# A change to a kernel

A Trainium2 kernel in raw Bass. Each change is traced through the code before it is run; then its result is given, and at the end why.

## The inputs

From the reference program:

~~~python
kernel_name = 'mk_cond_seq_d2_seqx_r4_29cc88'
~~~

The reference program's inputs, by name, type and shape:

~~~text
x: float32 [2, 1024, 288]
cond_1152: float32 [2, 288]
L0_cond_P: float32 [288, 64]
L0_cond_W: float32 [2016, 288]
L0_cond_b: float32 [2016]
L1_cond_qkv_w: float32 [288, 864]
L1_cond_qkv_b: float32 [864]
L1_cond_proj_w: float32 [288, 288]
L1_cond_proj_b: float32 [288]
L1_cond_fc1_w: float32 [288, 1152]
L1_cond_fc1_b: float32 [1152]
L1_cond_fc2_w: float32 [1152, 288]
L1_cond_fc2_b: float32 [288]
L1_cond_ada_w: float32 [288, 1728]
L1_cond_ada_b: float32 [1728]
~~~

## The kernel

This version passes the check below. Parts that the changes do not touch are left out, as marked.

~~~python
from contextlib import ExitStack
import concourse.bass as bass
from concourse import mybir
F32 = mybir.dt.float32
F16 = mybir.dt.float16
ALU = mybir.AluOpType
ACT = mybir.ActivationFunctionType
AX = mybir.AxisListType
B, T, D = 2, 1024, 288
R = 64
H, DH = 16, 18
MLP = 4 * D
P = 128
NT = B * T // P
CH = 512
NCH = B * T // CH
TPC = CH // P
BLK = ((0, 128), (128, 128), (256, 32))
NF = MLP // P
NSKEW = R * (R - 1) // 2
WTILES = 16
WROWS = NSKEW // WTILES
SQUARINGS = 16
FINE = 64.0
EPS = 1e-6
def build(nc, x, c, pmat, wskew, bskew, qkv_w, qkv_b, proj_w, proj_b, fc1_w, fc1_b, fc2_w, fc2_b, ada_w, ada_b, out):
    with ExitStack() as ctx:
        def sb(name, shape, dt=F32):
            return ctx.enter_context(nc.sbuf_tensor(name, shape, dt))
        def sem(name):
            return ctx.enter_context(nc.semaphore(name))
        psum = ctx.enter_context(nc.psum_tensor("psum", [P, 8, 512], F32))
        bank = [psum[:, i, :] for i in range(8)]
        X = sb("X", [P, NT, D])
        big = sb("big", [P, 22528])
        WL = big[0:WROWS, 0:WTILES * D].rearrange("p (t n) -> p t n", t=WTILES)
        o = WTILES * D
        ZT = big[:, 0:T]
        ROT = big[:, T:T + D].bitcast(F16).rearrange("p (s n) -> p s n", s=2)
        ZS = big[:, 5472:5472 + T].bitcast(F16).rearrange("p (s n) -> p s n", s=2)
        AD = big[:, T + D:T + 3 * D].rearrange("p (g n) -> p g n", g=2)
        ADA = big[:, o:o + 18 * D].rearrange("p (b n) -> p b n", b=3)
# ... lines 43 to 46 left out
        SWP = big[:, o:o + 3 * D].rearrange("p (b n) -> p b n", b=3)
        o += 3 * D
        WPG = big[:, WTILES * D:(WTILES + 3) * D].rearrange("p (b n) -> p b n", b=3)
        GATE0 = big[:, 12288:12288 + B * D].rearrange("p (b n) -> p b n", b=B)
        JUNK = big[0:WROWS, o:o + 4 * D].rearrange("p (a n) -> p a n", a=4)
        o += 6 * D
        assert o <= 22528 - 3 * B * T
        XT = big[:, 22528 - 3 * B * T:22528].rearrange("p (b t) -> p b t", b=3)
        stage = sb("stage", [P, 18 * D])
        SWQ = stage[:, 0:9 * D].rearrange("p (b n) -> p b n", b=3)
        SW2 = stage[:, 9 * D:18 * D].rearrange("p (b n) -> p b n", b=NF)
        WQ = sb("WQ", [P, 5, 3 * D], F16)
        WP = sb("WP", [P, B, 5, D], F16)
        W1 = sb("W1", [P, 5, MLP], F16)
        W2 = sb("W2", [P, 2, NF, D], F16)
        GATE = sb("GATE", [P, B, D])
        MOD = sb("MOD", [P, 4, 3, B])
# ... lines 64 to 69 left out
        def part(rows, *dims):
            n = 1
            for d in dims:
                n *= d
            a = scratch[0:rows, used[0]:used[0] + n]
            used[0] += n
            if len(dims) == 2:
                a = a.rearrange("p (a b) -> p a b", a=dims[0])
            if len(dims) == 3:
                a = a.rearrange("p (a b c) -> p a b c", a=dims[0], b=dims[1])
            return a
        VR = part(WROWS, 2, B, WTILES)
        BR = part(WROWS, WTILES)
        ADAB = part(1, 6 * D)
# ... lines 84 to 86 left out
        TWO = part(R, R)
        II = part(P, P)
        PS = part(P, 3, R)
        PT2 = part(P, D)
        CT = part(P, 3, B)
        SC = part(P, 3, 3, B)
        GA = part(P, 2 * R + 2)
        RI = part(P, R + 2)
        SG = part(P, R)
        RHO = part(R, R)
        ROWS = part(P, 4, R + 1)
        CO = part(P, R + 2)
        DJ = part(R, R)
        dg = part(R, 8)
        V2 = part(P, R)
        UP = part(R, B, R)
        NEGI = part(P, R)
        XX = part(P, 2 * R)
        YY = part(P, 2, 2 * R)
# ... lines 106 to 109 left out
        GATEB = scratch[0:1, o:o + 2 * D].rearrange("p (g n) -> p g n", g=2)
        SC32 = scratch[:, o + 2 * D:o + 2 * D + 96].rearrange("p (b n) -> p b n", b=3)
        ST = sb("ST", [P, 2, 8, NT])
        MV = sb("MV", [P, 2, NT, 2])
        BN = sb("BN", [P, 2, 6])
        SELV = sb("SELV", [P, 2 * DH], F16)
        ident16 = sb("ident16", [P, P], F16)
        MX = sb("MX", [P, NCH, 64])
        MRT = sb("MRT", [64, NCH, P], F16)
        RD = sb("RD", [P, 2, 2, 16])
        o = 0
        DX = D + 64
        XN = scratch[:, o:o + 2 * TPC * DX].rearrange("p (a t n) -> p a t n", a=2, t=TPC)
        o += 2 * TPC * DX
        T32 = scratch[:, o:o + 2 * CH].rearrange("p (a n) -> p a n", a=2)
        VG = scratch[:, 0:4 * CH].rearrange("p (a c g d) -> p a c g d", a=2, c=2, g=16)
        o += 2 * CH
        OT = [scratch[:, o + a_ * 5 * CH // 2:o + a_ * 5 * CH // 2 + CH] for a_ in range(2)]
        HT = scratch[:, o:o + 5 * CH].bitcast(F16).rearrange("p (a s n) -> p a s n", a=2, s=5)
        o += 5 * CH
        HV = scratch[:, o:o + 8 * D].bitcast(F16).rearrange("p (a h c s d) -> p a h c s d", a=4, h=H, c=2, s=2)
        assert o + 8 * D <= 4 * 2112 + 2 * D
        HQ = stage[:, 0:4096].bitcast(F16).rearrange("p (a w h c) -> p a w h c", a=TPC, w=2, h=H)
        TOK = scratch[:, 9312:9320]
        QKT = [big[:, 14336:22528].bitcast(F16).rearrange("p (w c) -> p w c", w=2),
               big[:, 0:8192].bitcast(F16).rearrange("p (w c) -> p w c", w=2)]
        VT = big[:, 8192:12288].bitcast(F16)
        E = big[:, 12288:12288 + 4 * CH].rearrange("p (a c n) -> p a c n", a=2, c=2)
        AO = stage[:, 0:NT * D].rearrange("p (b a e c d) -> p b a e c d", b=B, a=8, e=2, c=8)
        GT = [big[:, 0:NF * CH].bitcast(F16).rearrange("p (s f n) -> p s f n", s=2, f=NF),
              big[:, NF * CH:2 * NF * CH].bitcast(F16).rearrange("p (s f n) -> p s f n", s=2, f=NF)]
        G32 = big[:, 2 * NF * CH:2 * NF * CH + 2 * CH].rearrange("p (a n) -> p a n", a=2)
        YT = big[:, 2 * (NF + 1) * CH:2 * (NF + 1) * CH + 6 * D].rearrange("p (a n) -> p a n", a=6)
        B2ALL = stage[:, NT * D:NT * D + D]
        GB2 = scratch[:, 8704:8704 + B * D].rearrange("p (b n) -> p b n", b=B)
        gd = nc.dram_tensor("gate_rows", [2, B, D], F32, kind="Internal").ap()
        vd = nc.dram_tensor("skew_entries", [B, NSKEW], F32, kind="Internal").ap()
        in_p, in_c, in_w, in_br, in_ada, in_adab = (sem(n) for n in ("in_p", "in_c", "in_w", "in_br", "in_ada", "in_adab"))
        in_b2, x_bias = sem("in_b2"), sem("x_bias")
        gate_out, in_gate = sem("gate_out"), sem("in_gate")
        in_wq, in_wp, in_w1, in_w2 = (sem(n) for n in ("in_wq", "in_wp", "in_w1", "in_w2"))
        in_x = [sem(f"in_x{i}") for i in range(NCH)]
        consts = sem("consts")
        dense = sem("dense")
        pool_step = sem("pool_step")
        ct_clear = sem("ct_clear")
        silu_e = sem("silu_e")
        silu = sem("silu")
        row_psum = sem("row_psum")
        v_sum, v_all, v_out_done, up_clear, up_in = sem("v_sum"), sem("v_all"), sem("v_out_done"), sem("up_clear"), sem("up_in")
        gram = sem("gram")
        state0 = sem("state0")
        piv_row, piv_inv, coef, new = sem("piv_row"), sem("piv_inv"), sem("coef"), sem("new")
        rho_ready, row_ready = sem("rho_ready"), sem("row_ready")
        a_row, a_sign, two_ready = sem("a_row"), sem("a_sign"), sem("two_ready")
        fill_ready, fill_done = sem("fill_ready"), sem("fill_done")
        skew_psum, skew_ready = sem("skew_psum"), sem("skew_ready")
        exp_psum, exp_sb = sem("exp_psum"), sem("exp_sb")
        diag, root, basis = sem("diag"), sem("root"), sem("basis")
        rot_psum, rot_sb, z_split = sem("rot_psum"), sem("rot_sb"), sem("z_split")
        delta_ready, x_rot = sem("delta_ready"), sem("x_rot")
        weights = sem("weights")
        folded = sem("folded")
        mod_part = sem("mod_part")
        bn_s, stats, root2, scales = sem("bn_s"), sem("stats"), sem("root2"), sem("scales")
        ht_ones = sem("ht_ones")
        xn_ready, tr_ready, t32_ready, cast_done, split_done = (
            sem(n) for n in ("xn_ready", "tr_ready", "t32_ready", "cast_done", "split_done"))
        qk_ready, qk_high, qk_low = sem("qk_ready"), sem("qk_high"), sem("qk_low")
        att_const = sem("att_const")
        col_ready, col_done, dve_col_done = sem("col_ready"), sem("col_done"), sem("dve_col_done")
        vcol_ready, vcol_done = sem("vcol_ready"), sem("vcol_done")
        mr_psum, mr_ready = sem("mr_psum"), sem("mr_ready")
        max_in = [sem(f"max_in{i}") for i in range(NCH)]
        mx_ready, mx_used = sem("mx_ready"), sem("mx_used")
        s_ready, exp_done = sem("s_ready"), sem("exp_done")
        vg_psum, vg_ready, pv_ready, o_sum, o_norm = (sem(n) for n in ("vg_psum", "vg_ready", "pv_ready", "o_sum", "o_norm"))
        proj_ready, proj_mul, x_mid = sem("proj_ready"), sem("proj_mul"), sem("x_mid")
        fc1_ready, gelu_sb, g_high, g_low = sem("fc1_ready"), sem("gelu_sb"), sem("g_high"), sem("g_low")
        fc2_ready, y_mul, y_ready = sem("fc2_ready"), sem("y_mul"), sem("y_ready")
        y_out = [sem(f"y_out{i}") for i in range(6)]
        xn_main = sem("xn_main")
        vg_clear, ot_ready, o_turned = sem("vg_clear"), sem("ot_ready"), sem("o_turned")
        PIV = [bank[0], bank[1]]
        SPREAD = [bank[2], bank[5]]
        FILL = [bank[3], bank[4]]
        EXPM = bank[6]
        MISC = bank[7]
        TWOP, BELOW, IIP, ROTP = MISC[R:P, 0:R], MISC[:, 2 * R:3 * R + 2], bank[2][:, 0:2 * R], bank[5]
        UPPER, LOWER = slice(0, R), slice(R, P)
        XB = [bank[2], bank[3], bank[7], bank[4]]
        BRP = SPREAD[1][0:WROWS, D:D + WTILES]
        work = ["P'", (0, 0), (0, 1), (0, 2), (2, 0), (2, 1), (2, 2), (1, 0), (1, 1), (1, 2), (3, 0), (3, 1), (3, 2),
                "ada 0", "ada 1", (0, 3), (1, 3), "mod"]
        A_STEP = {"P'": 3, "ada 0": 1, "mod": 2, "ada 1": 1}
        ZT_AT = 34
        ADA_ROWS = ((0, 1, 3, 4), (2, 5))
        FG = len(work) - 1
        ADA1 = work.index("ada 1")
        XDONE = [work.index((i + 2, 2)) + 1 for i in range(2)]
        pieces = []
        for n, w in enumerate(work):
            pieces += [(n, p_) for p_ in range({"P'": 6, "mod": 3}.get(w, 4 if w[0] == "a" else 6 if w[1] == 3 else 4))]
        last_piece = {n: i for i, (n, _) in enumerate(pieces)}
        ROWS_AT = 4
        PRELUDE, KEEP, SHORT, THIN = 2, 320, 192, 96
        LAG = 2
        EXP_AT = 44
        piece_at, k, short, thin = [], 7, set(range(ROWS_AT, ROWS_AT + 3)), set()
        for n, w in enumerate(work):
            zt = w in ((0, 3), (1, 3))
            each = 1 if zt else A_STEP.get(w, 4)
            if zt:
                k = max(k, ZT_AT)
            mine = [k + i // each for i in range(sum(1 for m, _ in pieces if m == n))]
            (thin if zt else short).update(mine)
            piece_at += mine
            k = mine[-1] + 1
        def skew_now(k):
            n = B * (k - 7) if k < 12 else 5 + k - 7
            return range(n, min(n + (2 if k < 12 else 1), B * WTILES)) if k >= 7 else range(0)
        V_END = 33
        NEXP = 3 + SQUARINGS
        LAST = max(piece_at[-1] + 3, EXP_AT + NEXP + 3, R + 1)
        assert sum(len(skew_now(k)) for k in range(V_END + 1)) == B * WTILES
        assert all(piece_at[last_piece[work.index((i, 3))]] >= V_END for i in range(2))
        TURN1_AT = {2 * NCH: (3, 5, 7), 2 * NCH + 1: (5, 7, 8), 2 * NCH + 2: (3, 5, 7)}
        TURN_AT = ((5, 6, 7), (2, 4, 6), (2, 4, 6), ())
        DELTA_AT = ((4, 5, 6, 7), (1, 3, 5, 7))
        FC2_AT = (2, 4, 6, 8)
        def modulated(n):
            return n if n < NCH else n - NCH
        TRB = [bank[0], bank[1]]
        TR3 = [bank[0], bank[1], bank[4]]
        TR0 = [bank[0], bank[1], bank[7]]
        QB = [bank[7], bank[5], bank[6]]
        MXB, VB, PO = [bank[3], bank[4]], [bank[2], bank[7]], [bank[5], bank[6]]
        SB = [[bank[0], bank[1]], MXB]
        OB = VB
        FB = [bank[2], bank[3], bank[4]]
        YB = [bank[5], bank[6]]
        PARTS = ((0, 0, P), (1, 1, P), (2, 0, P), (3, 1, P), (0, 2, P), (1, 3, P), (4, 4, 98))
        TILES = (0, 2, 1, 3)
        NQ = 3 * TPC
        UB, CB = [bank[2], bank[5]], [bank[6], bank[7]]
        UNITS = 16 * B
        HALF = P // 2
        QSCALE = 8.0
        RANGE = 16.0
        MROW = 16.0
        MASK = (240.0, -60000.0)
        HALVES = 3 * DH
        MROWS = HALVES + 8
        jobs, slots = [], {}
        for pr in range(2 * NCH):
            for k in range(12 if pr < NCH else 8):
                slots.setdefault(6 * pr + 7 + k // 2, []).append(len(jobs))
                jobs.append((pr, k // 4, k % 4))
            for n in (0, 1):
                if pr == (4, 6)[n]:
                    slots.setdefault((36, 48)[n], []).append(len(jobs))
                    jobs.append(("max", n))
        JOB = {j: i for i, j in enumerate(jobs)}
        BY_DVE = [j[0] == 2 * NCH - 1 and i % 2 == 1 for i, j in enumerate(jobs)]
        NDVE = sum(BY_DVE)
        def copied(i):
            return (dve_col_done if BY_DVE[i] else col_done), sum(v == BY_DVE[i] for v in BY_DVE[:i + 1])
        AHEAD = {24 + 3 * s_: s_ for s_ in range(8)}
        LATER = {st: 1 for st in range(8)}
        ROWS_LATER, ROWS_BANK = {4: 2, 8: 3}, {4: VB[0], 8: MXB[0]}
        PAIRED = 10
        DVE_AT = 9
        FILL_AT = {1: CB[1], 2: CB[1], 49: UB[1], 50: UB[1], 51: UB[1], 52: UB[1]}
        EXP_TABLE_AT = 3 * NQ - 1
        NSLOT = 6 * 2 * NCH + 7 + 4
        assert max(slots) < NSLOT
        def unit(gu):
            n, i = divmod(gu, NQ)
            return n, i // 3, TILES[i // 3], i % 3
        def later(st):
            return [8 + sum(LATER.get(i, 0) for i in range(st)) + k for k in range(LATER.get(st, 0))]
        NORMS = [(0, TPC * n, TPC) for n in range(NCH)] + [(1, 0, TPC), (1, TPC, TPC), (1, 8, 8)]
        def operand(s_, c_, w, g, rows):
            b, u = divmod(s_, 16)
            return QKT[b][R * c_:R * c_ + rows, w, P * (4 * u + g):P * (4 * u + g + 1)]
        def small(s_, c_, w, g, e):
            b, u = divmod(s_, 8)
            at = P * (8 * u + g) + HALF * e
            return QKT[b][R * c_:R * c_ + MROWS, w, at:at + HALF]
        def columns(dst, first, q):
            return dst[:, P * first:P * (first + 16)].rearrange("p (v h m) -> p h v m", v=32, h=H)[:, 4 * q:4 * q + 4]
        block = ctx.enter_context(nc.Block())
        @block.sync
        def _(sp):
            for b, (r0, n) in enumerate(BLK):
                sp.dma_start(PS[0:n, b, :], pmat[r0:r0 + n, :]).then_inc(in_p, 16)
            sp.wait_ge(ct_clear, 1)
            for b, (r0, n) in enumerate(BLK):
                sp.dma_start(CT[0:n, b, :], c[:, r0:r0 + n].rearrange("b p -> p b"), allow_slow_non_contiguous=True).then_inc(in_c, 16)
            sp.dma_start(BR, bskew.rearrange("(p t) -> p t", p=WROWS)).then_inc(in_br, 16)
            sp.dma_start(WL, wskew.rearrange("(p t) n -> p t n", p=WROWS)).then_inc(in_w, 16)
            for i in (0, 2, 1, 3):
                b, a = divmod(TPC * i, 8)
                sp.dma_start(X[:, TPC * i:TPC * i + TPC, :], x[b].rearrange("(p a) d -> p a d", a=8)[:, a:a + TPC, :]).then_inc(in_x[i], 16)
            def staged(w, bias, dst, s_):
                sp.dma_start(dst[:, 0:2, :], w[0:2 * P, :].rearrange("(b p) n -> p b n", p=P)).then_inc(s_, 16)
                for g in range(3):
                    sp.dma_start(dst[32 * g:32 * g + 32, 2, :], w[2 * P:D, :]).then_inc(s_, 16)
                for g in range(2):
                    sp.dma_start(dst[96 + g:97 + g, 2, :], bias.rearrange("(a n) -> a n", a=1)).then_inc(s_, 16)
            staged(qkv_w, qkv_b, SWQ, in_wq)
            sp.dma_start(ADAB[:, :], ada_b.rearrange("(a n) -> a n", a=1)).then_inc(in_adab, 16)
            sp.dma_start(GATEB[:, :, :], ada_b.rearrange("(a g v n) -> a g v n", a=1, g=2, v=3)[:, :, 2, :]).then_inc(in_adab, 16)
            for b, (r0, n) in enumerate(BLK):
                sp.dma_start(ADA[0:n, b, :], ada_w[r0:r0 + n, :]).then_inc(in_ada, 16)
            staged(proj_w, proj_b, SWP, in_wp)
            staged(fc1_w, fc1_b, SW1, in_w1)
            sp.dma_start(SW2, fc2_w.rearrange("(b p) n -> p b n", p=P)).then_inc(in_w2, 16)
            sp.wait_ge(v_all, 1)
            sp.dma_start(vd.rearrange("b (p t) -> p b t", p=WROWS), VR[:, 1]).then_inc(v_out_done, 16)
            sp.wait_ge(v_out_done, 16)
            sp.wait_ge(up_clear, 1)
            for i in range(0, R - 1, 2):
                at, rows = i * (2 * R - 1 - i) // 2, min(2, R - 1 - i)
                src = bass.AP(tensor=vd.tensor, offset=vd.offset + at, ap=[[R - 2 - i, rows], [NSKEW, B], [1, R - 1 - i]])
                sp.dma_start(UP[i:i + rows, :, i + 1:R], src, allow_slow_non_contiguous=True).then_inc(up_in, 16)
            sp.wait_ge(weights, 5)
            src = bass.AP(tensor=fc2_b.tensor, offset=fc2_b.offset, ap=[[0, P], [1, D]])
            sp.dma_start(B2ALL, src).then_inc(in_b2, 16)
            sp.wait_ge(fill_done, ADA1 + 1)
            for g in range(2):
                sp.dma_start(gd[g], AD[32 * g:32 * g + B, 1, :]).then_inc(gate_out, 16)
            sp.wait_ge(gate_out, 32)
            for g, dst in ((0, GATE0), (1, GATE)):
                src = bass.AP(tensor=gd.tensor, offset=gd.offset + g * B * D, ap=[[0, P], [1, B * D]])
                sp.dma_start(dst.rearrange("p b n -> p (b n)"), src).then_inc(in_gate, 16)
            def max_row(n):
                if n < 2:
                    sp.wait_ge(*copied(JOB[("max", n)]))
                else:
                    sp.wait_ge(mr_ready, n - 1)
                for c_ in range(2):
                    at = 32 * P * (n % 2)
                    row = QKT[n // 2][R * c_ + MROWS:R * c_ + MROWS + 1, 0, at:at + 32 * P]
                    sp.dma_start(row.rearrange("p (u j) -> p u j", u=32), MRT[32 * c_:32 * c_ + 32, n, :]).then_inc(max_in[n], 16)
            for n in range(NCH):
                max_row(n)
            for t in range(NT):
                sp.wait_ge(y_ready, t + 1)
                sp.dma_start(out[t // 8].rearrange("(p a) d -> p a d", a=8)[:, t % 8, :], YT[:, t % 6, :]).then_inc(y_out[t % 6], 16)
            for j in range(6):
                sp.wait_ge(y_out[j], 16 * len(range(j, NT, 6)))
        @block.gpsimd
        def _(pool):
            steps = [0]
            def chain(ins):
                steps[0] += 1
                ins.then_inc(pool_step, 1)
                pool.wait_ge(pool_step, steps[0])
            pool.memset(CT[:, :, :], 0.0).then_inc(ct_clear, 1)
            chain(pool.memset(ident[:, :], 0.0))
            chain(pool.memset(below[:, :], -1.0))
            chain(pool.memset(GA[LOWER, :], 0.0))
            chain(pool.affine_select(out=ident[:, :], in_=ident[:, :], compare_op=ALU.not_equal, fill=1.0, base=0,
                                     pattern=[[-1, P]], channel_multiplier=1))
            for g in range(2):
                half = below[R * g:R * g + R, :]
                chain(pool.affine_select(out=half, in_=half, compare_op=ALU.is_gt, fill=0.0, base=LAG * g,
                                         pattern=[[-1, R + 2]], channel_multiplier=1))
            chain(pool.memset(SC32[:, :, :], 0.0))
            chain(pool.memset(ones[:, :], 1.0))
            chain(pool.tensor_scalar(TWO, ident[0:R, 0:R], 2.0, None, ALU.mult))
            pool.tensor_copy(GA[UPPER, R:2 * R], ident[0:R, 0:R]).then_inc(consts, 1)
            pool.wait_ge(consts, 1)
            for g in range(2):
                at = slice(R * g, R * g + R)
                chain(pool.tensor_scalar(NEGI[at, :], ident[at, at], -1.0, None, ALU.mult))
            pool.memset(UP[:, :, :], 0.0).then_inc(up_clear, 1)
            for g in range(2):
                for h in range(2):
                    chain(pool.tensor_copy(II[R * g:R * g + R, R * h:R * h + R], ident[R * g:R * g + R, R * g:R * g + R]))
            chain(pool.tensor_copy(order.rearrange("p (v m) -> p v m", v=16), ident.rearrange("p (m v) -> p v m", m=8)))
            for e in range(2):
                chain(pool.tensor_copy(pairs.rearrange("p (h e m) -> p e h m", h=H, e=2)[:, e],
                                       ident[:, P // 2 * e:P // 2 * e + P // 2].rearrange("p (h m) -> p h m", h=H)))
            pool.memset(MOD[:, :, :, :], 0.0).then_inc(consts, 1)
            pool.wait_ge(consts, 2)
            chain(pool.memset(lowrow[:, :], 0.0))
            chain(pool.memset(lowrow[64:P, :], -1.0))
            chain(pool.affine_select(out=lowrow[96:P, :], in_=lowrow[96:P, :], compare_op=ALU.not_equal, fill=0.0, base=0,
                                     pattern=[[0, 1]], channel_multiplier=1))
            for c_ in range(2):
                at = 2 * DH * c_
                chain(pool.tensor_tensor(SELV[:, DH * c_:DH * c_ + DH], ident[:, at:at + DH], ident[:, at + DH:at + 2 * DH], ALU.add))
            for src, dst, n, s_ in ((SWQ, WQ, 3 * D, in_wq), (SW1, W1, MLP, in_w1)):
                pool.wait_ge(s_, 96)
                chain(pool.tensor_scalar(src[:, 0:2, :], src[:, 0:2, :], FINE, None, ALU.mult))
                chain(pool.tensor_copy(dst[:, 0:2, :], src[:, 0:2, :]))
                pool.tensor_tensor(dst[:, 2:4, :], src[:, 0:2, :], dst[:, 0:2, :], ALU.subtract).then_inc(weights, 1)
                r = slice(0, 98)
                chain(pool.tensor_scalar(src[r, 2, :], src[r, 2, :], FINE, None, ALU.mult))
                chain(pool.tensor_copy(dst[r, 4, :], src[r, 2, :]))
                chain(pool.tensor_scalar(dst[r, 4, :], dst[r, 4, :], lowrow[r, :], None, ALU.mult))
                pool.tensor_tensor(dst[r, 4, :], src[r, 2, :], dst[r, 4, :], ALU.add).then_inc(weights, 1)
            pool.wait_ge(in_w2, 16)
            chain(pool.tensor_scalar(SW2, SW2, FINE, None, ALU.mult))
            chain(pool.tensor_copy(W2[:, 0], SW2))
            pool.tensor_tensor(W2[:, 1], SW2, W2[:, 0], ALU.subtract).then_inc(weights, 1)
            chain(pool.tensor_copy(TOK, ident[:, 0:8]))
            for j in range(1, 16):
                chain(pool.tensor_tensor(TOK, TOK, ident[:, 8 * j:8 * j + 8], ALU.add))
            for i in range(TPC):
                hot = TOK.unsqueeze(1).broadcast_to([P, H, 8])
                chain(pool.tensor_scalar(HQ[:, i, 0, :, HALVES:MROWS], hot, MASK[0], None, ALU.mult))
                chain(pool.tensor_scalar(HQ[:, i, 1, :, HALVES:MROWS], hot, -MASK[1], MASK[1], ALU.mult, ALU.add))
                chain(pool.memset(HQ[:, i, 0, :, MROWS:R], 0.0))
# ... lines 426 to 467 left out
        def _(pe):
            def clock(out, left, cols):
                pe.matmul(out[:, 0:cols], left, left[:, 0:1].broadcast_to([P, cols]), start=True, stop=True)
# ... lines 471 to 525 left out
            def skew_matrix():
                pe.wait_ge(consts, 2)
                pe.wait_ge(up_in, 16 * (R // 2))
                pe.matmul(IIP, ident[:, :], II[:, :], start=True, stop=True)
                for b in range(B):
                    o_ = EXPM[R * b:R * b + R, 0:R]
                    pe.matmul(o_, ident[0:R, 0:R], UP[:, b, :], start=True, stop=False)
                    mm = pe.matmul(o_, UP[:, b, :], NEGI[UPPER, :], start=False, stop=True)
                mm.then_inc(skew_psum, 1)
            def exp_step(n):
                if n == 0:
                    pe.wait_ge(skew_ready, 2)
                pe.wait_ge(exp_sb, n + 1)
                src = YY[:, n % 2, :]
                for h in range(2):
                    cols = slice(R * h, R * h + R)
                    for b in range(B):
                        g = slice(R * b, R * b + R)
                        lhs = (XX if n < 3 else src)[g, R - R * h:2 * R - R * h]
                        mm = pe.matmul(EXPM[g, cols], lhs, src[g, cols], start=True, stop=True)
                mm.then_inc(exp_psum, 1)
# ... lines 547 to 591 left out
            def kept(t):
                if t == 1:
                    pe.wait_ge(fill_done, FG + 1)
                pe.matmul(XB[t][:, 0:D], ident[:, :], X[:, t, :], start=True, stop=False)
# ... lines 596 to 628 left out
                for z, r in ((0, 0), (1, 0), (0, 1))[parts]:
                    if t == 0 and r:
                        pe.wait_ge(rot_sb, 4)
                    mm = pe.matmul(out[:, 0:D], ZS[g, z, P * a:P * a + P], ROT[g, r, :], start=t >= TPC and z + r == 0, stop=r == 1)
                    if r:
                        mm.then_inc(delta_ready, 1)
            def turn(n, blocks=(0, 1, 2)):
                attended = NCH <= n < 2 * NCH
                if attended:
                    pe.wait_ge(o_norm, 8 * ((n - NCH) // 2 + 1))
                for b in blocks:
                    r0, k = BLK[b]
                    idx = 3 * n + b
                    f = TR3[b] if attended else TR0[b] if n == 0 else TRB[idx % 2]
                    if NCH < n < 2 * NCH or idx in (6 * NCH, 6 * NCH + 1):
                        pe.wait_ge(split_done, idx - 2)
                    elif idx > 2 and n != NCH:
                        pe.wait_ge(cast_done, idx - 1)
                    for j in range(TPC):
                        cols = slice(P * j, P * j + P)
                        rows = 96 if b == 2 else P
                        if b == 0 and not attended:
                            pe.wait_ge(xn_main, TPC * modulated(n) + j + 1)
                        if b == 2 and not attended:
                            pe.wait_ge(xn_ready, modulated(n) + 1)
                        if n < NCH:
                            mm = pe.transpose(f[0:rows, cols], XN[:, n % 2, j, r0:r0 + rows], order[:, :])
                            continue
                        if not attended:
                            mm = pe.transpose(f[0:rows, cols], XN[:, n % 2, j, r0:r0 + rows], ident[:, :])
                            continue
                        at = D * (TPC * (n - NCH) + j) + r0
                        if b < 2:
                            mm = pe.transpose(f[:, cols], stage[:, at:at + P], pairs[:, :])
                        else:
                            for g in range(3):
                                mm = pe.matmul(f[32 * g:32 * g + 32, cols], stage[:, at:at + 32], pairs[:, :], start=True, stop=True)
                    mm.then_inc(tr_ready, 1)
            def maxima(s_):
                if s_ % 2 == 0:
                    for q in (2, 3):
                        pe.wait_ge(*copied(JOB[(s_ // 2, 1, q)]))
                if s_ == 0:
                    pe.wait_ge(x_rot, NT)
                else:
                    pe.wait_ge(mx_used, s_)
                for g in range(8):
                    for e in range(2):
                        for c_ in range(2):
                            mm = pe.matmul(MXB[c_][HALF * e:HALF * e + HALF, HALF * g:HALF * g + HALF], small(s_, c_, 0, g, e),
                                           small(s_, c_, 1, g, e), start=True, stop=True)
                mm.then_inc(mx_ready, 1)
            def max_turn(out, n):
                pe.wait_ge(mx_used, 4 * (n + 1))
                return pe.transpose(out[0:64, 0:P], MX[:, n, :], ident[:, :])
            def v_columns(out, pr, q):
                for hh in range(4):
                    mm = pe.matmul(out[0:4 * DH, P * hh:P * hh + P],
                                   HV[:, 2 * (pr // 2 % 2) + pr % 2, 4 * q + hh].rearrange("p c s d -> p (c s d)"), ident16[:, :],
                                   start=True, stop=True)
                return mm
            def job(i):
                if i == 0:
                    pe.wait_ge(att_const, 1)
                if i >= 2:
                    pe.wait_ge(*copied(i - 2))
                out = CB[i % 2]
                if jobs[i][0] == "max":
                    max_turn(out, jobs[i][1]).then_inc(col_ready, 1)
                    return
                pr, w, q = jobs[i]
                pe.wait_ge(qk_low, 6 * pr + 3 + w + 1)
                if w == 2:
                    mm = v_columns(out, pr, q)
                else:
                    for hh in range(4):
                        for c_ in range(2):
                            mm = pe.matmul(out[R * c_:R * c_ + R, P * hh:P * hh + P], HQ[:, 2 * (pr % 2) + c_, w, 4 * q + hh, :],
                                           ident16[:, :], start=True, stop=True)
                mm.then_inc(col_ready, 1)
            def qkv(gu):
                n, i, a, w = unit(gu)
                if gu % NQ == 0:
                    pe.wait_ge(split_done, 3 * n + 2)
                    if n == 0:
                        pe.wait_ge(weights, 2)
                        pe.wait_ge(ht_ones, 2)
                if gu >= 2:
                    pe.wait_ge(qk_low, gu - 1)
                for p_, (a_, w_, r) in enumerate(PARTS):
                    if gu % NQ == 0 and p_ == 6:
                        pe.wait_ge(split_done, 3 * n + 3)
                    mm = pe.matmul(UB[gu % 2][:, 0:D], HT[0:r, n % 2, a_, P * a:P * a + P], WQ[0:r, w_, D * w:D * w + D],
                                   start=(p_ == 0), stop=(p_ == 6))
                mm.then_inc(qk_ready, 1)
            for t, parts in ((0, slice(0, 2)), (1, slice(0, 2)), (0, slice(2, 3)), (1, slice(2, 3)), (2, slice(0, 3)), (3, slice(0, 3))):
                delta(t, parts)
            for _ in range(3):
                clock(PIV[1], ident[:, :], 2 * P)
            for t in range(TPC, TPC + 2):
                delta(t)
                clock(PIV[1], ident[:, :], 2 * P)
            turn(0)
            for t in range(TPC + 2, 2 * TPC):
                delta(t)
                clock(CB[0], ident[:, :], 2 * P)
            for gu in range(NSLOT):
                n, m = divmod(gu, NQ)
                if n < NCH:
                    if m in TURN_AT[n]:
                        turn(n + 1, (TURN_AT[n].index(m),))
                    qkv(gu)
                for i in slots.get(gu, ()):
                    job(i)
                if gu in FILL_AT:
                    if gu == NQ * NCH + 1:
                        pe.wait_ge(qk_low, NQ * NCH)
                    clock(FILL_AT[gu], ident[:, :], P)
                if gu in AHEAD:
                    maxima(AHEAD[gu])
                if n + 2 < NCH and m in DELTA_AT[n]:
                    delta(TPC * (n + 2) + DELTA_AT[n].index(m))
            def scores(s_):
                if s_ % 8 == 0:
                    pe.wait_ge(max_in[s_ // 8], 32)
                if 1 <= s_ <= PAIRED:
                    pe.wait_ge(exp_done, s_)
                if s_ > PAIRED:
                    pe.wait_ge(exp_done, s_ - 1)
                    pe.wait_ge(mr_ready, 2)
                for g in range(4):
                    for c_ in range(2):
                        mm = pe.matmul(SB[s_ % 2 if s_ > PAIRED else 0][c_][:, P * g:P * g + P], operand(s_, c_, 1, g, MROWS + 1),
                                       operand(s_, c_, 0, g, MROWS + 1), start=True, stop=True)
                mm.then_inc(s_ready, 1)
            def v_late(w, q):
                pe.wait_ge(vg_ready, w)
                if q >= 2:
                    pe.wait_ge(vcol_done, 4 * (w - 4) + q - 1)
                v_columns(VB[q % 2], w, q).then_inc(vcol_ready, 1)
            def v_groups(w):
                if w < 4:
                    pe.wait_ge(*copied(JOB[(w, 2, 3)]))
                else:
                    pe.wait_ge(vcol_done, 4 * (w - 4) + 4)
                if w >= 2:
                    pe.wait_ge(o_norm, 2 * (w - 1))
                for g in range(16):
                    at, to = P * (16 * (w % 4) + g), 2 * DH * (g % 8)
                    mm = pe.matmul(VB[g // 8][:, to:to + 2 * DH], VT[0:4 * DH, at:at + P], SELV[0:4 * DH, :], start=True, stop=True)
                mm.then_inc(vg_psum, 1)
            def values(s_):
                w, q = divmod(s_, 4)
                pe.wait_ge(exp_done, s_ + 1)
                if q == 0:
                    pe.wait_ge(vg_ready, w + 1)
                for c_ in range(2):
                    if q == 0 and w:
                        pe.wait_ge(ot_ready, 2 * w + c_ - 1)
                    for g in range(4):
                        mm = pe.matmul(PO[c_][32 * g:32 * g + 32, P * q:P * q + P], VG[:, w % 2, c_, 4 * q + g, :],
                                       E[:, s_ % 2, c_, P * g:P * g + P], start=True, stop=True)
                mm.then_inc(pv_ready, 1)
            def turn_values(w):
                pe.wait_ge(vg_ready, min(w + 2, UNITS // 4))
                if w == 0:
                    pe.wait_ge(mr_ready, 1)
                if w:
                    pe.wait_ge(o_norm, 2 * w)
                if 4 <= w + 2 < UNITS // 4:
                    pe.wait_ge(vcol_done, 4 * (w - 2) + 4)
                for c_ in range(2):
                    pe.wait_ge(ot_ready, 2 * w + c_ + 1)
                    for q in range(4):
                        mm = pe.transpose(OB[c_][:, P * q:P * q + P], OT[c_][:, P * q:P * q + P], ident[:, :])
                    mm.then_inc(o_turned, 1)
            pe.wait_ge(cast_done, 3 * NCH)
            pe.wait_ge(*copied(JOB[(NCH - 1, 2, 3)]))
            scores(0)
            pe.wait_ge(col_done, len(jobs) - NDVE)
            pe.wait_ge(dve_col_done, NDVE)
            v_groups(0)
            for st in range(UNITS + 3):
                if 1 <= st < UNITS:
                    scores(st)
                for s_ in later(st):
                    maxima(s_)
                if 1 <= st <= UNITS:
                    values(st - 1)
                if st in ROWS_LATER:
                    pe.wait_ge(vg_ready, st // 4 + 1)
                    max_turn(ROWS_BANK[st], ROWS_LATER[st]).then_inc(mr_psum, 1)
                if st % 4 < 2 and 4 <= st // 4 + 1 < UNITS // 4:
                    for q in range(2 * (st % 4), 2 * (st % 4) + 2):
                        v_late(st // 4 + 1, q)
                if st >= 4 and st % 4 == 2:
                    turn_values(st // 4 - 1)
                if st % 4 == 3 and st // 4 + 1 < UNITS // 4:
                    v_groups(st // 4 + 1)
            def project(n):
                pe.wait_ge(split_done, 3 * n + 2)
                if n == NCH:
                    pe.wait_ge(folded, 2 * B)
                for j in range(TPC):
                    t = TPC * (n - NCH) + j
                    if t >= 3:
                        pe.wait_ge(proj_mul, t - 2)
                    for p_, (a_, w_, r) in enumerate(PARTS):
                        if j == 0 and p_ == 6:
                            pe.wait_ge(split_done, 3 * n + 3)
                        mm = pe.matmul(QB[t % 3][:, 0:D], HT[0:r, n % 2, a_, P * j:P * j + P], WP[0:r, t // 8, w_, :], start=(p_ == 0), stop=(p_ == 6))
                    mm.then_inc(proj_ready, 1)
            turn(NCH)
            for n in range(NCH, 2 * NCH):
                turn(n + 1)
                project(n)
            def fc1(n):
                pe.wait_ge(split_done, 3 * n + 2)
                if n == 2 * NCH:
                    pe.wait_ge(weights, 4)
                for m in range(NF):
                    if m in TURN1_AT.get(n, ()):
                        turn(n + 1, (TURN1_AT[n].index(m),))
                    idx = NF * (n - 2 * NCH) + m
                    if idx >= 3:
                        pe.wait_ge(gelu_sb, idx - 2)
                    if n > 2 * NCH and m in FC2_AT:
                        fc2(n - 1, FC2_AT.index(m))
                    for p_, (a_, w_, r) in enumerate(PARTS):
                        if m == 0 and p_ == 6:
                            pe.wait_ge(split_done, 3 * n + 3)
                        mm = pe.matmul(FB[idx % 3], W1[0:r, w_, P * m:P * m + P], HT[0:r, n % 2, a_, :], start=(p_ == 0), stop=(p_ == 6))
                    mm.then_inc(fc1_ready, 1)
            def fc2(n, j):
                c_ = n - 2 * NCH
                if c_ == 0:
                    pe.wait_ge(weights, 5)
                g = GT[c_ % 2]
                t = TPC * c_ + j
                if t >= 2:
                    pe.wait_ge(y_mul, t - 1)
                cols = slice(P * j, P * j + P)
                for f in range(NF):
                    if j == 0:
                        pe.wait_ge(g_low, NF * c_ + f + 1)
                    for a_, w_ in ((0, 0), (1, 0), (0, 1)):
                        mm = pe.matmul(YB[t % 2][:, 0:D], g[:, a_, f, cols], W2[:, w_, f, :], start=(f == 0 and a_ + w_ == 0), stop=(f == NF - 1 and w_ == 1))
                mm.then_inc(fc2_ready, 1)
            for n in range(2 * NCH, 3 * NCH):
                fc1(n)
            for j in range(TPC):
                fc2(3 * NCH - 1, j)
        @block.scalar
        def _(act):
            act.wait_ge(in_c, 48)
            act.activation(SC[:, 0], CT[:, :, :], ACT.Exp, scale=-1.0).then_inc(silu_e, 1)
            def fill_out(n):
                act.wait_ge(fill_ready, n + 1)
                f = FILL[n % 2]
                if work[n] == "P'":
                    cp = act.copy(PT2[:, :], f[:, 0:D])
                elif work[n] == "mod":
                    act.wait_ge(consts, 2)
                    fv = f[:, 0:3 * P].rearrange("p (m v b) -> p v m b", m=3, v=4)[:, :, :, 0:B]
                    for q in range(2):
                        cp = act.activation(MOD[:, q:4:2, 0:2, :], fv[:, q:4:2, 0:2, :], ACT.Copy, scale=FINE, bias=FINE * q)
                        for rep in range(3):
                            cp = act.activation(MOD[32 * rep:32 * rep + 32, q:4:2, 2, :], fv[0:32, q:4:2, 2, :], ACT.Copy, scale=FINE, bias=FINE * q)
                            if rep < 2 or q == 0:
                                cp.then_inc(mod_part, 1)
                elif work[n][0] == "a":
                    g = int(work[n][-1])
                    rows = 32 * len(ADA_ROWS[g])
                    if g:
                        act.mul(AD[0:32, 1, :], f[0:32, 0:D], FINE).then_inc(mod_part, 1)
                        cp = act.mul(AD[32:64, 1, :], f[32:64, 0:D], 1.0 / (FINE * FINE))
                    else:
                        cp = act.copy(AD[0:rows, g, :], f[0:rows, 0:D])
                else:
                    i, b = work[n]
                    if b < 3:
                        k = BLK[b][1]
                        cp = act.copy(XT[0:k, b, CH * i:CH * i + CH], f[0:k, :])
                    else:
                        act.wait_ge(v_all, 1)
                        cp = act.mul(ZT[:, CH * i:CH * i + CH], f[:, :], 1.0 / RANGE)
                cp.then_inc(fill_done, 1)
            for k in range(LAST + 1):
                if k < R - 1:
                    act.wait_ge(piv_inv, k + 1)
                    act.activation(RHO[:, k:k + 1], RI[UPPER, k:k + 1], ACT.Sqrt, scale=1.0).then_inc(rho_ready, 1)
# ... lines 920 to 933 left out
            def norm_root(q):
                l, t0, k = NORMS[q]
                act.wait_ge(stats, q + 1)
                act.activation(ST[:, l, 1, t0:t0 + k], ST[:, l, 0, t0:t0 + k], ACT.Sqrt).then_inc(root2, 1)
# ... lines 938 to 1011 left out
            def exponentials(s_):
                act.wait_ge(s_ready, s_ + 1)
                if s_ >= 2:
                    act.wait_ge(pv_ready, s_ - 1)
                act.activation(E[:, s_ % 2, :, :], psum[:, 3:5, :] if s_ > PAIRED and s_ % 2 else psum[:, 0:2, :], ACT.Exp, scale=DH ** -0.5 / (QSCALE * QSCALE)).then_inc(exp_done, 1)
            def v_out(w):
                act.wait_ge(vg_psum, w + 1)
                if w == 0:
                    act.wait_ge(vg_clear, 2)
                if w >= 2:
                    act.wait_ge(pv_ready, 4 * w - 4)
                for v in range(2):
                    cp = act.mul(VG[:, w % 2, :, 8 * v:8 * v + 8, 0:DH],
                                 VB[v][:, 0:16 * DH].rearrange("p (g c d) -> p c g d", g=8, c=2), 1.0 / QSCALE)
                cp.then_inc(vg_ready, 1)
            def values_out(w):
                act.wait_ge(pv_ready, 4 * w + 4)
                if w >= 1:
                    act.wait_ge(o_turned, 2 * w)
                for c_ in range(2):
                    act.copy(OT[c_], PO[c_]).then_inc(ot_ready, 1)
            for st in range(UNITS + 1):
                if st < UNITS:
                    exponentials(st)
                if st == 0:
                    v_out(0)
                if st in ROWS_LATER:
                    act.wait_ge(mr_psum, ROWS_LATER[st] - 1)
                    act.mul(MRT[:, ROWS_LATER[st], :], ROWS_BANK[st][0:64, 0:P], 1.0 / MROW).then_inc(mr_ready, 1)
                if st < DVE_AT:
                    if st >= 4 and st % 4 == 0:
# ... lines 1043 to 1045 left out
            def product_out(t):
                act.wait_ge(proj_ready, t + 1)
                if t >= 6:
                    act.wait_ge(x_mid, t - 5)
                act.mul(YT[:, t % 6, :], QB[t % 3][:, 0:D], 1.0 / (FINE * FINE)).then_inc(proj_mul, 1)
# ... lines 1051 to 1062 left out
            def gelu(n):
                for m in range(NF):
                    if m in TURN1_AT.get(n, ()):
                        turn_out(n + 1, 1, (TURN1_AT[n].index(m),))
                    if n == 2 * NCH + 1 and m == 2:
                        norm_root(NCH + 2)
                    idx = NF * (n - 2 * NCH) + m
                    act.wait_ge(fc1_ready, idx + 1)
                    if idx >= 2:
                        act.wait_ge(g_low, idx - 1)
                    act.activation(G32[:, idx % 2, :], FB[idx % 3], ACT.Gelu, scale=1.0 / (FINE * FINE)).then_inc(gelu_sb, 1)
# ... lines 1074 to 1076 left out
        def _(dve):
# ... lines 1078 to 1083 left out
            def silu_cond():
                dve.wait_ge(silu_e, 1)
                dve.tensor_scalar(SC[:, 1], SC[:, 0], 1.0, None, ALU.add).then_inc(silu_e, 1)
                dve.wait_ge(silu_e, 2)
                dve.reciprocal(SC[:, 2], SC[:, 1]).then_inc(silu_e, 1)
                dve.wait_ge(silu_e, 3)
                dve.tensor_tensor(SC32[:, :, 0:B], SC[:, 2], CT[:, :, :], ALU.mult).then_inc(silu, 1)
            def skew_entries(k):
                for n in skew_now(k):
                    if n == 0:
                        dve.wait_ge(in_w, 16)
                        dve.wait_ge(row_psum, 2)
                    if n >= 4:
                        dve.wait_ge(v_sum, n - 3)
                    t, b = divmod(n, B)
                    dve.tensor_tensor_reduce(JUNK[:, n % 4, :], WL[:, t, :], SPREAD[b][0:WROWS, 0:D], 1.0, 0.0, ALU.mult, ALU.add,
                                             VR[:, 0, b, t:t + 1]).then_inc(v_sum, 1)
            def sign(j):
                dve.scalar_tensor_tensor(out=SG[LOWER, j:j + 1], in0=GA[LOWER, j + LAG:j + LAG + 1], scalar=0.0, in1=TWOP[:, j:j + 1],
                                         op0=ALU.is_ge, op1=ALU.mult).then_inc(a_sign, 1)
# ... lines 1104 to 1171 left out
            def stat(l, t):
                idx = NT * l + t
                if t >= 2 or l:
                    dve.wait_ge(bn_s, 2 * idx - 2)
                dve.bn_stats(BN[:, t % 2, :], XB[t][:, 0:D] if t < TPC and l == 0 else X[:, t, :]).then_inc(bn_s, 1)
                dve.wait_ge(bn_s, 2 * idx + 1)
                dve.bn_aggr(MV[:, l, t, :], BN[:, t % 2, :]).then_inc(bn_s, 1)
            def norm_var(q):
                l, t0, k = NORMS[q]
                dve.wait_ge(bn_s, 2 * (NT * l + t0 + k))
                dve.tensor_scalar(ST[:, l, 0, t0:t0 + k], MV[:, l, t0:t0 + k, 1], EPS, None, ALU.add).then_inc(stats, 1)
# ... lines 1183 to 1197 left out
            def source(n, l, tiles=range(TPC)):
                if 2 <= n < NCH or n >= 2 * NCH + 2:
                    dve.wait_ge(tr_ready, 3 * n - 3)
                for j in tiles:
                    t = TPC * (n % NCH) + j
                    dve.tensor_scalar(XN[:, n % 2, j, 0:D], X[:, t, :], MV[:, l, t, 0:1], ST[:, l, 6, t:t + 1],
                                      ALU.subtract, ALU.mult).then_inc(xn_main, 1)
                if tiles[-1] < TPC - 1:
                    return
                dve.wait_ge(xn_main, TPC * (modulated(n) + 1))
                dve.tensor_copy(XN[:, n % 2, :, D:DX].rearrange("p t (a c) -> p t a c", a=2),
                                XN[:, n % 2, :, D - 32:D].unsqueeze(2).broadcast_to([P, TPC, 2, 32])).then_inc(xn_ready, 1)
# ... lines 1210 to 1222 left out
            def maximum(s_):
                dve.wait_ge(mx_ready, s_ + 1)
                n, u = divmod(s_, 4)
                dve.tensor_reduce(MX[:, n, :].rearrange("p (c g) -> p c g", c=2)[:, :, 8 * u:8 * u + 8],
                                  psum[:, 3:5, :].rearrange("p a (g c) -> p a g c", g=8), AX.X, ALU.max,
                                  negate=True).then_inc(mx_used, 1)
            def rotated(t, measured=True):
                dve.wait_ge(delta_ready, t + 1)
                dve.tensor_tensor(X[:, t, :], FILL[t % 2][:, 0:D], X[:, t, :], ALU.add).then_inc(x_rot, 1)
                if not measured:
                    return
                dve.wait_ge(x_rot, t)
                if t % TPC:
                    stat(0, t - 1)
                if t % TPC == TPC - 1:
                    dve.wait_ge(x_rot, t + 1)
                    stat(0, t)
# ... lines 1240 to 1254 left out
            def low(gu):
                n, i, a, w = unit(gu)
                dve.wait_ge(qk_high, gu + 1)
                src = UB[gu % 2][:, 0:D].rearrange("p (h d) -> p h d", h=H)
                if w == 2:
                    hi, lo = HV[:, 2 * (n % 2) + i // 2, :, i % 2, 0, :], HV[:, 2 * (n % 2) + i // 2, :, i % 2, 1, :]
                else:
                    hi = HQ[:, i, w, :, 0:DH]
                    lo = HQ[:, i, w, :, 2 * DH:3 * DH] if w else HQ[:, i, w, :, DH:2 * DH]
                dve.scalar_tensor_tensor(out=lo, in0=src, scalar=QSCALE / (FINE * FINE), in1=hi,
                                         op0=ALU.mult, op1=ALU.subtract).then_inc(qk_low, 1)
            def job_out(i):
                pr, w, q = jobs[i]
                dve.wait_ge(col_ready, i + 1)
                dve.tensor_copy(columns(QKT[pr // 4][:, w, :], 16 * (pr % 4), q),
                                CB[i % 2].rearrange("p (h v m) -> p h v m", h=4, v=32)).then_inc(dve_col_done, 1)
# ... lines 1271 to 1316 left out
            def values_out(w):
                dve.wait_ge(pv_ready, 4 * w + 4)
                dve.wait_ge(o_turned, 2 * w)
                for c_ in range(2):
                    dve.tensor_copy(OT[c_], PO[c_]).then_inc(ot_ready, 1)
            def v_late_out(w, q):
                dve.wait_ge(vcol_ready, 4 * (w - 4) + q + 1)
                dve.tensor_copy(columns(VT, 16 * (w - 4), q)[0:4 * DH],
                                VB[q % 2][0:4 * DH, :].rearrange("p (h v m) -> p h v m", h=4, v=32)).then_inc(vcol_done, 1)
            for st in range(UNITS + 3):
                for s_ in later(st):
# ... lines 1328 to 1336 left out
            def middle(t0, k):
                for t in range(t0, t0 + k):
                    dve.wait_ge(x_mid, t + 1)
                    stat(1, t)
# ... lines 1341 to 1383 left out
            def result(n, j):
                t = TPC * (n - 2 * NCH) + j
                dve.wait_ge(fc2_ready, t + 1)
                if t == 0:
                    dve.wait_ge(in_gate, 32)
                if t >= 6:
                    dve.wait_ge(y_out[t % 6], 16 * (t // 6))
                dve.tensor_tensor(YT[:, t % 6, :], YB[t % 2][:, 0:D], GATE[:, t // 8, :], ALU.mult).then_inc(y_mul, 1)
                dve.wait_ge(y_mul, t + 1)
                dve.wait_ge(x_bias, t + 1)
                dve.tensor_tensor(YT[:, t % 6, :], YT[:, t % 6, :], X[:, t, :], ALU.add).then_inc(y_ready, 1)
# ... lines 1395 to 1400 left out
_INS = ["x", "cond_1152", "L0_cond_P", "L0_cond_W", "L0_cond_b", "L1_cond_qkv_w", "L1_cond_qkv_b", "L1_cond_proj_w",
        "L1_cond_proj_b", "L1_cond_fc1_w", "L1_cond_fc1_b", "L1_cond_fc2_w", "L1_cond_fc2_b", "L1_cond_ada_w", "L1_cond_ada_b"]
def kernel(**inputs):
# ... lines 1404 to 1409 left out
    for name in _INS:
        a = _np.ascontiguousarray(inputs[name])
        arrays[f"in_{name}_dram"] = a
        args.append(nc.dram_tensor(f"in_{name}_dram", a.shape, _mybir.dt.from_np(a.dtype), kind="ExternalInput").ap())
    args.append(nc.dram_tensor("out_0_dram", (2, 1024, 288), _mybir.dt.float32, kind="ExternalOutput").ap())
# ... lines 1415 to 1418 left out
~~~

## The check

Each version is built for the chip and then run in the instruction-level simulator with its race detector on. The run must end, and the outputs must be finite and agree with the reference within bounds. A version can fail by a data race, a semaphore race, a deadlock, NaN or inf, wrong values, a read of memory that it has not written, or a refusal by the build. The simulator fills memory that was never written with NaN and refuses most reads of bytes that still belong to an earlier tile. The race detector takes semaphore waits and drains, with what follows from them, as order. Queue order serves between TensorE's matmuls and transposes, except in the row-tile case below; on another engine it does not order a compute instruction's write after an earlier compute instruction's read, whatever the distance. It also counts as data races, when nothing orders them, two engines on one PSUM bank and 32-partition quadrant, reads included; two matmuls from different row tiles of one tiling mode into one bank and quadrant; and two Pool instructions in which different Q7 cores both read or both write the same 16 partitions, the cores being counted from each operand's start partition. A wait on an engine's compute instruction covers its earlier compute instructions. Most reads of SBUF or PSUM bytes last written under another tensor's name are refused, padding included.

## Change 1, to the kernel above

~~~diff
--- before.py
+++ after.py
@@ -275,9 +275,9 @@
         def copied(i):
             return (dve_col_done if BY_DVE[i] else col_done), sum(v == BY_DVE[i] for v in BY_DVE[:i + 1])
         AHEAD = {24 + 3 * s_: s_ for s_ in range(8)}
-        LATER = {st: 1 for st in range(8)}
-        ROWS_LATER, ROWS_BANK = {4: 2, 8: 3}, {4: VB[0], 8: MXB[0]}
-        PAIRED = 10
+        LATER = {st: 2 for st in range(4)}
+        ROWS_LATER, ROWS_BANK = {2: 2, 4: 3}, {2: VB[0], 4: MXB[0]}
+        PAIRED = 6
         DVE_AT = 9
         FILL_AT = {1: CB[1], 2: CB[1], 49: UB[1], 50: UB[1], 51: UB[1], 52: UB[1]}
         EXP_TABLE_AT = 3 * NQ - 1
~~~

### Trace

1. The diff has one hunk.
- `LATER` changes from one maxima unit in each of steps 0..7 to two in each of steps 0..3. It drives `later(st)` on PE and DVE, MXB (banks 3 and 4), MX, and the semaphores mx_ready and mx_used.
- `ROWS_LATER` and `ROWS_BANK` move max row 2 from step 4 to step 2 (still VB[0], bank 2), and row 3 from step 8 to step 4 (still MXB[0], bank 3). They touch MRT, mr_psum and mr_ready.
- `PAIRED` goes from 10 to 6, so `scores` and `exponentials` use the second bank pair from s_ = 7.

2. LATER. `later(0)` = [8, 9], `later(1)` = [10, 11], `later(2)` = [12, 13], `later(3)` = [14, 15], and later steps give nothing. All of 8..15 appear once and in order. Can two maxima in one step overwrite MXB before DVE reads it? `maxima(9)` has `pe.wait_ge(mx_used, s_)` with 9, and `maximum(8)` raises mx_used to 9. `maxima(15)` waits for 15 in the same way. The copied QKT columns were already waited for by `pe.wait_ge(col_done, len(jobs) - NDVE)` and its DVE partner. This part closes.

3. PAIRED and bank 3. Up to s_ = 6, scores use banks 0 and 1 and wait for `exp_done, s_`. s_ = 7 uses MXB and waits for exp_done 6 and `pe.wait_ge(mr_ready, 2)`. The last maxima unit, 15, is issued in step 3. Row 3 goes to bank 3 in step 4, after `max_turn` waits for mx_used 16, so DVE has finished reading MXB. ACT evacuates bank 3 and raises mr_ready to 2, and only then does scores(7) write it. For s_ = 8, exp_done 7 says exp(6) has left banks 0 and 1. `exponentials` selects banks by the same test. Bank 3 is safe.

4. Does anything stop at row 3? In step 4 PE waits for vg_ready 2, meaning unit group 1 has been evacuated. The earlier placement of row 2 in step 4 asked for the same value, so v_out(1) had to come before ACT's mr_psum wait of step 4; its exact line is left out. On the printed lines no new cycle appears. SP's `max_row(2)` and `max_row(3)` wait for mr_ready 1 and 2, which simply arrive sooner.

5. Row 2 and bank 2. In step 2 PE runs scores(2), maxima(12), maxima(13), values(1), then `pe.wait_ge(vg_ready, st // 4 + 1)` with 2 // 4 + 1 = 1. `max_turn(VB[0], 2)` waits for mx_used 12 and writes bank 2, partitions 0..63, columns 0..127. The group-0 contents were read by v_out(0), which vg_ready 1 covers. That write is safe.

6. Who writes bank 2 next? Formerly it was `turn_values(0)` in step 6, guarded by `if w == 0: pe.wait_ge(mr_ready, 1)`; v_groups(1) of step 3 came before row 2. Now row 2 comes first, and step 3 ends with `v_groups(1)`, since 3 % 4 == 3. It writes `VB[g // 8][:, to:to + 2 * DH]`: for g = 0..7, all 128 partitions of bank 2, columns 0..287. Those cover the transposed row.

7. Is ACT's `act.mul(MRT[:, ROWS_LATER[st], :], ROWS_BANK[st][0:64, 0:P], ...)` ordered before that write? It comes after `exponentials(2)` and increments mr_ready. PE's waits after max_turn are:
- scores(3): exp_done 3, reached by exponentials(2), which ACT issues before the mul.
- maxima(14) and maxima(15): mx_used 14 and 15, counts raised by DVE's maximum.
- values(2): exp_done 3 again; q is 2, so there is no vg_ready wait.
- v_groups(1): `copied(JOB[(1, 2, 3)])`, already met. `if w >= 2` skips the o_norm wait.

None names mr_ready or exp_done 4. Part of DVE's step loop is left out, but `maximum` itself waits only for mx_ready, and no printed line carries ACT's read to DVE.

8. The collision follows. The Trainium skill's PSUM page says two engines on one bank and quadrant at once raise an error, and that access must be guarded by bank and quadrant. Here ACT reads bank 2, quadrants 0 and 1, while PE's write to them has no order against that read. PE may even replace the row before it is copied, spoiling MRT and so the scores of batch 1, but the unordered pair comes first.

9. Weighing: the maxima doubling and the second score pair close on mx_used and mr_ready. The missing order between row 2's evacuation and v_groups(1) exists on every schedule that the printed waits allow. The forecast is a data race on bank 2; wrong values would be only its consequence.

Verdict before the run: it fails with a data race (chance of passing: 5 in 100).

### Result

The version failed with a data race.

~~~text
PsumBankConflict: PSUM bank conflict (core 0): PE WRITE(psum) and the earlier Activation READ(psum) both use PSUM bank 2, partitions 0-31, and nothing orders them: the earlier instruction is Activation instruction #322 and engine PE is only synchronized with Activation instructions through #321.
Prior Instruction I-5986 : ACT Activation wait:S[mr_psum]>=1 out=[dt.float16@MRT_set+256:[[512, 64], [1, 128]]] in=[dt.float32@psum_set+1024:[[4096, 64], [1, 128]], 0, 0.0625, 0] func=ActivationFunctionType.Identity  update:S[mr_ready]++1
Current Instruction I-3255 :  PE Matmult wait:S[col_done]>=24 out=[dt.float32@psum_set+1024:[[4096, 128], [1, 36]]] in=[dt.float16@SELV_set:[[36, 72], [1, 36]], dt.float16@big_set+18432:[[45056, 72], [1, 128]]] start_tensor_calc=True stop_tensor_calc=True tile_size=(128, 128) tile_position=(0, 0) 
~~~

## Trying a fix

Steps 6 and 7 found this fault: Activation #322 is the `act.mul` that reads row 2 and increments `mr_ready`, and the Matmult is group 0 of `v_groups(1)`. PE is ordered only through #321. The repair must supply `mr_ready` 1 before that write.

~~~diff
--- before.py
+++ after.py
@@ -774,4 +774,6 @@
                 if w >= 2:
                     pe.wait_ge(o_norm, 2 * (w - 1))
+                if w == 1:
+                    pe.wait_ge(mr_ready, 1)
                 for g in range(16):
                     at, to = P * (16 * (w % 4) + g), 2 * DH * (g % 8)
~~~

The wait puts the read of bank 2 before the first matmul of v_groups(1). No cycle appears on printed lines: the evacuation needs exponentials(2) and mr_psum 1, both fed by PE work before the end of step 3. Row 3 in bank 3 already has its guard in scores(7). The remaining risk lies in the left-out ACT and DVE step lines, whose old order may have rested on later rows. Chance of passing: 90 in 100.

The patched version passed the check.

The run confirms that the wait orders the row-2 evacuation before `v_groups(1)` writes bank 2, and that no other fault shows in the simulator; the patched version was not run on a chip. It cures the fault and keeps the whole change. It gives up only the overlap of that evacuation with `v_groups(1)`. The count `mr_ready` 1 is not the only one that would serve: a wait for `exp_done` 4 at the same place would also order the write, because ACT issues `exponentials(3)` after the mul. The printed code shows no other write that lacks this order: `scores(7)` already waits for mr_ready 2, which covers row 3.

## Why change 1 failed

The deciding rule is the check's: two engines on one PSUM bank and quadrant need an order, reads included. The PSUM page of the Trainium skill also requires it. In the passing kernel row 2 came in step 4, after `v_groups(1)`, and the next writer of bank 2 was the guarded `turn_values(0)`.

On a chip, by that page, accesses that coincide give error 1004 and wrong data; without the order the row may also be overwritten before it is copied (not run).

The trace in hindsight. The list in step 7 is incomplete: `maxima(14)` also waits for `copied(JOB[(s_ // 2, 1, q)])` with q = 2 and 3, which PE had already met before step 0 and which order nothing about the mul. Steps 6 and 7 decided it; step 6 holds, and the conclusion of step 7 stands without the missing wait: the first names the new next writer of bank 2, the second finds that PE's waits stop just short of the mul. Step 4 rested on ACT's left-out `v_out(1)` line, and step 7 on DVE's partly left-out loop; the message confirms the missing order. The patched version's pass settles, for the simulator, that the doubled maxima, row 3 in step 4 and the earlier score pair are ordered. The trace named no independent second fault.

To carry over. When a change moves a PSUM write and its evacuation to another step, find the next writer of that bank and quadrant in the new order and check that it is ordered after the evacuation, by its own wait or by an earlier one; a wait placed before the old next writer may now come too late.
